# A change to a kernel

A Trainium2 kernel in raw Bass. Each change is traced through the code before it is run; then its result is given, and at the end why.

## The inputs

From the reference program:

~~~python
kernel_name = 'mk_xattn_seq_d1_seqx_r2_0bd140'
~~~

The reference program's inputs, by name, type and shape:

~~~text
x: float32 [16, 512, 512]
ctx_1024: float32 [16, 512, 512]
mask_BxSxS2_ik1: int32 [16, 512, 512]
L0_xattn_Wq: float32 [512, 512]
L0_xattn_bq: float32 [512]
L0_xattn_Wk: float32 [512, 512]
L0_xattn_bk: float32 [512]
L0_xattn_Wv: float32 [512, 512]
L0_xattn_bv: float32 [512]
L0_xattn_Wo: float32 [512, 512]
L0_xattn_bo: float32 [512]
L0_xattn_ln_g: float32 [512]
L0_xattn_ln_b: float32 [512]
~~~

## The kernel

This version passes the check below. Parts that the changes do not touch are left out, as marked.

~~~python
from contextlib import ExitStack
import concourse.bass as bass
from concourse import mybir
FP32 = mybir.dt.float32
FP32R = mybir.dt.float32r
BF16 = mybir.dt.bfloat16
INT32 = mybir.dt.int32
ALU = mybir.AluOpType
ACT = mybir.ActivationFunctionType
AX = mybir.AxisListType
NB = 16
L = 512
H = 512
P = 128
NH = 16
D = H // NH
HG = P // D
NG = NH // HG
NC = L // P
NK = H // P
EPS = 1e-5
SCALE = float(D) ** -0.5
MASKED = float(2 ** 60)
ROOT = float(2 ** 30)
LOWEST = -3.0e38
FULL = 16
UPS = NG * NC
UNITS = NB * UPS
GROUPS = NB * NG
LOOK = 6
START = -15
END = UNITS + 2
LAST = GROUPS - 1
SS, PS, CS, VS, WS = 3, 3, 4, 4, 2
MADE = 2 * NG
AWAKE = {-12: 9, -10: 4, -9: 4, -8: 4, -7: 4, -6: 4}
KEPT = 4
STACKED = 3 * FULL
ROWS_IN = 2 * FULL
class Plan:
    SLOT = {0: ("V", 0, 3), 1: ("O", -1, 0), 2: ("O", -1, 1), 3: ("O", -1, 2), 4: ("O", -1, 3),
            5: ("K", 1, 0), 6: ("Q", 1, 0), 7: ("Q", 1, 1), 8: ("K", 1, 1), 9: ("K", 1, 2),
            10: ("Q", 1, 2), 11: ("Q", 1, 3), 12: ("K", 1, 3), 13: ("V", 1, 0),
            14: ("V", 1, 1), 15: ("V", 1, 2)}
    FIRST_CASTS = {-15: ((0, 0), (0, 1)), -14: ((0, 2), (0, 3)), -13: ((1, 0), (1, 1)),
                   -12: ((1, 2), (1, 3))}
    CASTS = {14: ((1, 0),), 15: ((1, 1),), 0: ((1, 2), (1, 3)), 3: ((0, 0), (0, 1)),
             4: ((0, 2), (0, 3))}
    SPLITS = {1: ((1, 0), (1, 1), (1, 2), (1, 3)), 4: ((0, 0), (0, 1)), 5: ((0, 2), (0, 3))}
    BY_VECTOR = (8, 9, 10)
    MASKS = {13: 0, 14: 1, 15: 2, 1: 3}
    MAKE = {-7: ("K", 0, 2), -6: ("Q", 0, 2), -5: ("Q", 0, 3), -4: ("K", 0, 3)}
    LOADED = (4, 4, 8, 5)
    BIASED = (None, None, 6, 3)
    INVERSE, NORMED, SCALED = (3, 3, 3, 4), (4, 4, 4, 8), (7, 7, 6, 9)
    def __init__(self):
        self.at, self.no, self.qk, self.v, self.o, self.unit = {}, {}, {}, {}, {}, {}
        self.qk_list = []
        for y in range(START, END):
            kind, seq, n = self.SLOT[y % UPS]
            seq += y // UPS
            if not 0 <= seq < NB or y >= UNITS:
                continue
            tile = (kind, seq, n)
            self.at[y], self.unit[tile] = tile, y
            self.no[tile] = len(self.no)
            if kind in "QK":
                self.qk[tile] = len(self.qk_list)
                self.qk_list.append(tile)
            else:
                kinds = self.v if kind == "V" else self.o
                kinds[tile] = len(kinds)
        self.second_bank = [tile for tile, n in self.no.items() if n % 2 and n < 10]
        for n in range(NC):
            self.o["O", NB - 1, n] = NC * (NB - 1) + n
        self.ring = {}
        for y in range(START, END):
            for item in (self.score(y, 0), self.score(y, 1), self.score(y, 2), self.score(y, 3),
                         self.mask(y), self.sums(y)):
                if item:
                    self.ring[item] = len(self.ring)
    def score(self, y, h):
        a = y + LOOK
        return ("A", a // NC, a % NC, h) if 0 <= a < UNITS else None
    def sums(self, y):
        g, k = divmod(y - 4, NC)
        return ("S", g) if k == 0 and 0 <= g < GROUPS else None
    def stack_group(self, y):
        g, k = divmod(y + 8, NC)
        return g if k == 0 and 0 <= g < GROUPS else None
    def mask(self, y):
        s, kc = (y + 3) // UPS, self.MASKS.get(y % UPS)
        return ("M", s, kc) if kc is not None and 0 <= s < NB else None
    def casts(self, y, when):
        if y in self.FIRST_CASTS:
            return [(0, use, t) for use, t in self.FIRST_CASTS[y]]
        seq = y // UPS + (2 if y % UPS > 8 else 1)
        return [(seq, use, t) for use, t in when.get(y % UPS, ())] if 0 < seq < NB else []
    def by_vector(self, tile):
        y = self.unit[tile]
        return y > 0 and y % UPS in self.BY_VECTOR
    def rows_ahead(self, y, leads):
        return [self.at[y + lead] for n, lead in enumerate(leads)
                if lead and self.at.get(y + lead, "-")[0] == "O" and self.at[y + lead][2] == n]
    def rows_due(self, y, lags):
        return [self.at[y - lag] for n, lag in enumerate(lags)
                if self.at.get(y - lag, "-")[0] == "O" and self.at[y - lag][2] == n]
    def max_group(self, y):
        g, k = divmod(y + 2, NC)
        return g if k == 0 and 0 <= g < GROUPS else None
    def tile(self, y):
        return self.at.get(y)
    def before(self, tile):
        same = [y for t, y in self.unit.items() if y < self.unit[tile]
                and (t in self.second_bank) == (tile in self.second_bank)]
        return self.at[max(same)] if same else None
PLAN = Plan()
def cast_no(seq, use, t):
    return 2 * NK * seq + NK * (1 - use if seq else use) + t
def xattn_program(nc, x, xT, cT, mask, WqT, WkT, WvT, WoT, bq, bk, bv, bo, ln_g, ln_b, out):
    w_scratch = nc.dram_tensor("w_scratch", (2 * NG, P, 2, NK, P), FP32, kind="Internal").ap()
    stack_scratch = nc.dram_tensor("stack_scratch", (2, KEPT, 2, P, L), FP32, kind="Internal").ap()
    max_scratch = nc.dram_tensor("max_scratch", (2, HG, 2, HG, NC, D), FP32, kind="Internal").ap()
    with ExitStack() as ctx:
        def sb(name, shape, dt=FP32):
            return ctx.enter_context(nc.sbuf_tensor(name, shape, dt))
        def banks(name, n):
            return ctx.enter_context(nc.psum_tensor(name, [P, n, L], FP32))
        with ExitStack() as landed:
            def land(name, shape):
                return landed.enter_context(nc.sbuf_tensor(name, shape, FP32))
            c_raw, x_raw = land("c_raw", [P, NK, L]), land("x_raw", [P, NK, L])
            wo_raw = land("wo_raw", [P, NK, H])
            mask_raw = land("mask_raw", [P, CS, L]), land("mask_raw2", [P, CS, L])
            bv_all = land("bv_all", [P, NG, P])
        c_lo, x_lo = sb("c_lo", [P, NK, L], FP32R), sb("x_lo", [P, NK, L], FP32R)
        wo_lo = sb("wo_lo", [P, NK, H], FP32R)
# ... lines 138 to 155 left out
        bo_all = sb("bo_all", [P, H])
# ... lines 157 to 171 left out
        proj_bank = banks("proj_bank", 1)
        def sem(name):
            return ctx.enter_context(nc.semaphore(name))
# ... lines 175 to 182 left out
        bv_wide = sem("bv_wide")
        bv_wo = sem("bv_wo")
        bo_ready = sem("bo_ready")
# ... lines 186 to 193 left out
        hi_out, lo_out, v_out, o_out = sem("hi_out"), sem("lo_out"), sem("v_out"), sem("o_out")
# ... lines 195 to 201 left out
        halves_kept, minus_ones = sem("halves_kept"), sem("minus_ones")
# ... lines 203 to 217 left out
        def landing(use, t):
            if use < 2:
                return (c_raw, x_raw)[use][:, t]
            return mask_raw[t % 2][:, 2 + t // 2].bitcast(INT32)
        wk_raw = probs[:, 0].rearrange("p t (n c) -> p t n c", n=NG)
        wq_raw = probs[:, 1].rearrange("p t (n c) -> p t n c", n=NG)
        def by_tile(t):
            return t.rearrange("p n (t c) -> p t n c", t=NK).bitcast(FP32R)
        def make_weights(eng, ops, tile):
            i = PLAN.qk[tile]
            src = (wq_raw if tile[0] == "Q" else wk_raw)[:, :, tile[2]]
            if i >= WS:
                eng.wait_ge(proj_done, PLAN.no[PLAN.qk_list[i - WS]] + 1)
            if i:
                eng.wait_ge(first_lo, i)
            ops.tensor_copy(w_tile[:, i % WS, 0], src).then_inc(first_hi, 1)
            eng.wait_ge(first_hi, i + 1)
            ops.tensor_tensor(w_tile[:, i % WS, 1], src, w_tile[:, i % WS, 0].bitcast(FP32),
                              ALU.subtract).then_inc(first_lo, 1)
        def last_bank(n):
            other = 1 - PLAN.ring["S", LAST] % 2
            return (proj_bank[:, 0], ring[:, other], exp_banks[:, 2], exp_banks[:, 3])[n]
        def bank(tile):
            return (ctx_bank if tile in PLAN.second_bank else proj_bank)[:, 0]
        block = ctx.enter_context(nc.Block())
        @block.sync
        def _(sp):
            def load_weight(w, dst, done):
                sp.dma_start(dst, w.rearrange("(t p) n -> p t n", p=P)).then_inc(done, FULL)
            def load_input(seq, use, tiles=range(NC)):
                if use == 0 and seq:
                    sp.wait_ge(proj_done, PLAN.no["V", seq - 1, NC - 1] + 1)
                elif use == 1 and seq:
                    sp.wait_ge(proj_done, PLAN.no["Q", seq - 1, NG - 1] + 1)
                elif seq >= 2:
                    sp.wait_ge(proj_done, PLAN.no["O", seq - 2, NC - 1] + 1)
                elif seq:
                    sp.wait_ge(wk_scratch, 2 * FULL)
                for t in tiles:
                    sp.dma_start(landing(use, t),
                                 (cT, xT, mask)[use][seq, t * P:(t + 1) * P, :]).then_inc(
                                     in_loaded[use][t], FULL)
            def scratch(w, parts, split, done):
                sp.wait_ge(split, 2)
                for part in range(2):
                    sp.dma_start(w_scratch[w * NG:(w + 1) * NG, :, part].rearrange("n p t c -> p n (t c)"),
                                 parts[part]).then_inc(done, FULL)
            def load_weights(tile):
                i = PLAN.qk[tile]
                if i < MADE:
                    return
                sp.wait_ge(proj_done, PLAN.no[PLAN.qk_list[i - WS]] + 1)
                sp.wait_ge(wk_scratch if tile[0] == "K" else wq_scratch, 2 * FULL)
                w = (0 if tile[0] == "K" else NG) + tile[2]
                sp.dma_start(w_tile[:, i % WS].bitcast(FP32), w_scratch[w]).then_inc(
                    w_loaded[i % WS], FULL)
            def load_row(tile):
                n = PLAN.o[tile]
                if n >= NC:
                    sp.wait_ge(rows_stored[n % NC], FULL * (n // NC))
                else:
                    sp.wait_ge(wq_scratch, 2 * FULL)
                sp.dma_start(rows[:, n % NC], x[tile[1], tile[2] * P:(tile[2] + 1) * P, :]).then_inc(
                    rows_loaded[n % NC], FULL)
            def store_row(tile):
                n = PLAN.o[tile]
                sp.wait_ge(row_done, n + 1)
                sp.dma_start(out[tile[1], tile[2] * P:(tile[2] + 1) * P, :], rows[:, n % NC]
                             ).then_inc(rows_stored[n % NC], FULL)
            load_weight(WkT, probs[:, 0], wk_loaded)
            load_input(0, 0)
            load_weight(WqT, probs[:, 1], wq_loaded)
            load_input(0, 1)
            for dst, src in ((bk_s, bk), (bq_s, bq)):
                sp.dma_start(dst[:, :], src).then_inc(qk_bias_loaded, FULL)
            load_weight(WvT, probs[:, 2], wv_loaded)
            load_input(0, 2)
            def keep_halves(tile):
                g, i = tile[1] * NG + tile[2], PLAN.qk[tile]
                done = (q_stacked if tile[0] == "Q" else k_stacked)
                if g >= KEPT:
                    sp.wait_ge(done[(g - KEPT) % SS], STACKED * ((g - KEPT) // SS + 1))
                kept = stack_scratch[0 if tile[0] == "Q" else 1, g % KEPT]
                sp.wait_ge(hi_out, i + 1)
                sp.dma_start(kept[0], qk_hi[:, :].bitcast(FP32)).then_inc(halves_kept, FULL)
                sp.wait_ge(lo_out, i + 1)
                sp.dma_start(kept[1], qk_lo[:, :].bitcast(FP32)).then_inc(halves_kept, FULL)
            def stack(kind, g):
                if g >= SS:
                    sp.wait_ge(scored, 2 * NC * (g - SS + 1))
                sp.wait_ge(halves_kept, 2 * FULL * (PLAN.qk[kind, g // NG, g % NG] + 1))
                dst, done = (q_stack, q_stacked) if kind == "Q" else (k_stack, k_stacked)
                kept = stack_scratch[0 if kind == "Q" else 1, g % KEPT]
                for part, src in enumerate((0, 1, 0) if kind == "Q" else (0, 0, 1)):
                    sp.dma_start(
                        dst[part * D:(part + 1) * D, g % SS * HG:(g % SS + 1) * HG, :].bitcast(FP32),
                        kept[src].rearrange("(h d) n -> d h n", d=D)).then_inc(done[g % SS], FULL)
            def store_maxes(g):
                sp.wait_ge(max_turned, g + 1)
                if g >= 2:
                    sp.wait_ge(max_loaded[(g - 2) % SS], ROWS_IN * ((g - 2) // SS + 1))
                if g >= SS:
                    sp.wait_ge(scored, 2 * NC * (g - SS + 1))
                sp.dma_start(max_scratch[g % 2].rearrange("b a h c i -> (b a h c) i"),
                             max_turns[:, :]).then_inc(max_stored, FULL)
            def load_maxes(g):
                sp.wait_ge(max_stored, FULL * (g + 1))
                for part in range(2):
                    row = q_stack[3 * D + part:3 * D + part + 1, g % SS * HG:(g % SS + 1) * HG, :]
                    sp.dma_start(
                        row.bitcast(FP32).rearrange("p h (c b i) -> p (h c) b i", c=NC, b=HG),
                        max_scratch[g % 2, :, part:part + 1].rearrange("b a h c i -> a (h c) b i")
                    ).then_inc(max_loaded[g % SS], FULL)
            for y in range(START, END):
                if PLAN.stack_group(y):
                    stack("Q", PLAN.stack_group(y))
                if PLAN.max_group(y) is not None:
                    store_maxes(PLAN.max_group(y))
                tile = PLAN.tile(y + 1)
                if tile and tile[0] in "QK":
                    load_weights(tile)
                tile = PLAN.tile(y - 1)
                if tile and tile[0] in "QK":
                    keep_halves(tile)
                    if PLAN.qk[tile] < 2:
                        stack(tile[0], 0)
                if PLAN.max_group(y) is not None:
                    load_maxes(PLAN.max_group(y))
                if PLAN.stack_group(y + 1):
                    stack("K", PLAN.stack_group(y + 1))
                if y == -1:
                    scratch(1, (total[:, :, :], rows[:, :, :]), wq_split, wq_scratch)
                if y == 0:
                    scratch(0, (ctx_hi[:, :].bitcast(FP32), ctx_lo[:, :].bitcast(FP32)), wk_split,
                            wk_scratch)
                for tile in PLAN.rows_ahead(y, PLAN.LOADED):
                    load_row(tile)
                seq, at = y // UPS + 1, y % UPS
                if at == 1 and 0 < seq < NB:
                    load_input(seq, 0)
                if at in range(6, 6 + NC) and 0 < seq < NB:
                    load_input(seq, 2, (at - 6,))
                if at == 13 and 0 <= seq < NB - 1:
                    load_input(seq + 1, 1)
                if y == 1:
                    load_weight(WoT, wo_raw[:, :, :], wo_loaded)
                    for dst, src in ((bv_s, bv), (bo_all, bo), (g_all, ln_g), (b_all, ln_b)):
                        sp.dma_start(dst[:, :], src).then_inc(consts_loaded, FULL)
                for tile in PLAN.rows_due(y - 1, PLAN.SCALED):
                    store_row(tile)
                if y == UNITS - 2:
                    for n in range(NC - 1):
                        load_row(("O", NB - 1, n))
            load_row(("O", NB - 1, NC - 1))
            for n in range(NC):
                store_row(("O", NB - 1, n))
            for n in range(NC):
                sp.wait_ge(rows_stored[n], FULL * NB)
        @block.gpsimd
        def _(pool):
            ident = total[:, 0, 0:P]
            nc.gpsimd.memset(ident, 0.0).then_inc(consts_made, 1)
            nc.gpsimd.memset(eps_t[:, :], EPS).then_inc(consts_made, 1)
            nc.gpsimd.memset(half_t[:, :], -0.5).then_inc(consts_made, 1)
            nc.gpsimd.memset(ones[:, :], 1.0).then_inc(consts_made, 1)
            nc.gpsimd.memset(masked_t[:, :], MASKED).then_inc(consts_made, 1)
            pool.wait_ge(consts_made, 5)
            nc.gpsimd.affine_select(out=ident, in_=ident, compare_op=ALU.not_equal,
                                    fill=1.0, base=0, pattern=[[-1, P]],
                                    channel_multiplier=1).then_inc(consts_made, 1)
            pool.wait_ge(consts_made, 6)
            nc.gpsimd.tensor_scalar(ident_bf[:, :], ident, -1.0, None,
                                    ALU.mult).then_inc(consts_made, 1)
            def split_lo(seq, use, t):
                hi, lo = ((c_hi, c_lo), (x_hi, x_lo))[use]
                pool.wait_ge(hi_split, cast_no(seq, use, t) + 1)
                nc.gpsimd.tensor_tensor(lo[:, t], landing(use, t), hi[:, t].bitcast(FP32),
                                        ALU.subtract).then_inc(lo_split, 1)
            def add_bias(tile):
                n = PLAN.o[tile]
                pool.wait_ge(bo_ready, 1)
                pool.wait_ge(rows_loaded[n % NC], FULL * (n // NC + 1))
                nc.gpsimd.tensor_tensor(rows[:, n % NC], rows[:, n % NC], bo_all[:, :],
                                        ALU.add).then_inc(row_biased, 1)
            def add_probs(g, k):
                u = g * NC + k
                pool.wait_ge(exps, 2 * u + 2)
                if k == 1:
                    if g >= 1:
                        pool.wait_ge(ring_filled, PLAN.ring["S", g - 1] + 1)
                    else:
                        pool.wait_ge(wq_scratch, 2 * FULL)
                    first = probs[:, (u - 1) % PS]
                else:
                    pool.wait_ge(adds, 4 * g + 1)
                    first = total[:, :, :]
                nc.gpsimd.tensor_tensor(total[:, :, :], first, probs[:, u % PS],
                                        ALU.add).then_inc(adds, 1)
            def add_half(g, wave):
                u = g * NC + 3
                heads = slice(2 - 2 * wave, 4 - 2 * wave)
                pool.wait_ge(exps, 2 * u + wave + 1)
                pool.wait_ge(adds, 4 * g + 2)
                nc.gpsimd.tensor_tensor(total[:, heads], total[:, heads], probs[:, u % PS, heads],
                                        ALU.add).then_inc(adds, 1)
            def split_max(g):
                pool.wait_ge(ring_free, PLAN.ring["A", g, NC - 1, HG - 1] + 1)
                if g >= 1:
                    pool.wait_ge(max_turned, g)
                nc.gpsimd.tensor_copy(max_parts[:, 0], maxes[:, g % 2]).then_inc(max_rounded, 1)
                pool.wait_ge(max_rounded, g + 1)
                nc.gpsimd.tensor_tensor(max_parts[:, 1], maxes[:, g % 2],
                                        max_parts[:, 0].bitcast(FP32),
                                        ALU.subtract).then_inc(max_split, 1)
            def inverse_deviation(tile):
# ... lines 433 to 437 left out
                nc.gpsimd.tensor_tensor(rstd[:, at], moments[:, n % NC, 1:2], eps_t[:, :],
                                        ALU.add).then_inc(eps_added, 1)
                pool.wait_ge(eps_added, n + 1)
                nc.gpsimd.tensor_tensor(rstd[:, at], rstd[:, at], half_t[:, :],
# ... lines 442 to 445 left out
            def scale_row(tile):
                n = PLAN.o[tile]
                pool.wait_ge(row_normed, n + 1)
                if n == 0:
                    pool.wait_ge(consts_loaded, 4 * FULL)
                nc.gpsimd.tensor_tensor(rows[:, n % NC], rows[:, n % NC], g_all[:, :],
                                        ALU.mult).then_inc(row_scaled, 1)
                pool.wait_ge(row_scaled, n + 1)
                nc.gpsimd.tensor_tensor(rows[:, n % NC], rows[:, n % NC], b_all[:, :],
                                        ALU.add).then_inc(row_done, 1)
            def low_weights(src, hi, lo, done):
                pool.wait_ge(done, 1)
                nc.gpsimd.tensor_tensor(lo, src, hi.bitcast(FP32), ALU.subtract).then_inc(done, 1)
            for y in range(START, END):
# ... lines 460 to 481 left out
                if y == 12:
                    pool.wait_ge(bv_wo, 1)
                    pool.wait_ge(wo_split, 1)
                    nc.gpsimd.tensor_tensor(wo_lo[:, :, :], wo_raw[:, :, :],
                                            wo_hi[:, :, :].bitcast(FP32),
                                            ALU.subtract).then_inc(wo_split, 1)
            for n in range(NC):
                m = PLAN.o["O", NB - 1, n]
                pool.wait_ge(bo_ready, 1)
                pool.wait_ge(rows_loaded[n], FULL * (m // NC + 1))
                nc.gpsimd.tensor_tensor(rows[:, n], rows[:, n], bo_all[:, :],
                                        ALU.add).then_inc(tail_biased, 1)
            for n in range(NC):
                inverse_deviation(("O", NB - 1, n))
        @block.scalar
        def _(act):
            def seed(u, wave):
                s, kc = u // UPS, u % NC
                if u % UPS < NC:
                    act.wait_ge(ring_free, PLAN.ring["M", s, kc] + 1)
                if u >= 1:
                    act.wait_ge(exps, 2 * u - 1 + wave)
                else:
                    act.wait_ge(banks_written, 1)
                nc.scalar.copy(exp_banks[:, 2 - 2 * wave:4 - 2 * wave, :],
                               biasT[:, kc:kc + 1, :].to_broadcast([P, 2, L])).then_inc(seeded, 1)
            def convert_mask(s, c):
                words = landing(2, c).bitcast(FP32)
                act.wait_ge(in_loaded[2][c], FULL * (s + 1))
                nc.scalar.activation(words, words.bitcast(INT32), ACT.Square,
                                     scale=ROOT).then_inc(mask_scaled, 1)
                act.wait_ge(mask_scaled, s * NC + c + 1)
                if s >= 1:
                    act.wait_ge(ring_free, PLAN.ring["A", s * NG - 1, c, HG - 1] + 1)
                    act.wait_ge(ring_filled, PLAN.ring["M", s - 1, NC - 1] + 1)
                nc.scalar.activation(bias[:, c], words, ACT.Relu, bias=masked_t[:, 0:1],
                                     scale=-1.0).then_inc(bias_ready, 1)
            def exp(u, wave):
# ... lines 520 to 523 left out
                if u >= PS and wave == 0:
                    g, kc = divmod(u - PS, NC)
                    act.wait_ge(ctx_mm, u - PS + (2 if g == LAST else 1))
                    if g == LAST:
                        pass
# ... lines 529 to 535 left out
            def evacuate(tile):
                kind, seq, n = tile
                act.wait_ge(proj_done, PLAN.no[tile] + 1)
                if kind == "V":
                    m = seq * NC + n
                    if m >= VS:
                        s, kc = divmod(m - VS, NC)
                        act.wait_ge(ctx_mm, s * UPS + 3 * NC + kc + 1)
                    nc.scalar.copy(v[:, m % VS], bank(tile)).then_inc(v_out, 1)
                else:
# ... lines 546 to 553 left out
            def normalise_row(tile):
                n = PLAN.o[tile]
                act.wait_ge(shift_ready, n + 1)
                nc.scalar.activation(rows[:, n % NC], rows[:, n % NC], ACT.Identity,
                                     bias=shift[:, n % NC:n % NC + 1],
                                     scale=rstd[:, n % NC:n % NC + 1]).then_inc(row_normed, 1)
            def cast(seq, use, t):
                act.wait_ge(in_loaded[use][t], FULL * (seq + 1))
                if seq:
                    act.wait_ge(proj_done, PLAN.no[("V", "Q")[use], seq - 1, NC - 1] + 1)
                nc.scalar.copy((c_hi, x_hi)[use][:, t], landing(use, t)).then_inc(hi_split, 1)
            act.wait_ge(consts_made, 5)
            nc.scalar.copy(warm[:, :], eps_t[:, :]).then_inc(table_loaded, 1)
            for y in range(START, END):
                for wave in range(2):
# ... lines 569 to 572 left out
                    tile = PLAN.tile(y - 1)
                    if wave == 0 and tile and tile[0] != "O" and not PLAN.by_vector(tile):
# ... lines 575 to 586 left out
                for c in PLAN.casts(y, PLAN.CASTS):
                    cast(*c)
                for tile in PLAN.rows_due(y, PLAN.NORMED):
                    normalise_row(tile)
                s, c = divmod(y + 8, UPS)
                if c < NC and 0 <= s < NB:
                    convert_mask(s, c)
            for n in range(NC):
                normalise_row(("O", NB - 1, n))
        @block.vector
        def _(dve):
            def split(src, hi, lo, done):
                nc.vector.tensor_copy(hi, src).then_inc(done, 1)
                dve.wait_ge(done, 1)
                nc.vector.tensor_tensor(lo, src, hi.bitcast(FP32), ALU.subtract).then_inc(done, 1)
            nc.vector.memset(k_stack[3 * D:3 * D + 2, :, :].bitcast(FP32),
                             -1.0).then_inc(minus_ones, 1)
            dve.wait_ge(wk_loaded, FULL)
            make_weights(dve, nc.vector, ("K", 0, 0))
            dve.wait_ge(wq_loaded, FULL)
            nc.vector.tensor_scalar(probs[:, 1], probs[:, 1], SCALE, None,
                                    ALU.mult).then_inc(wq_scaled, 1)
            dve.wait_ge(wq_scaled, 1)
            make_weights(dve, nc.vector, ("Q", 0, 0))
            dve.wait_ge(qk_bias_loaded, 2 * FULL)
            nc.vector.tensor_scalar(bq_s[:, :], bq_s[:, :], SCALE, None,
                                    ALU.mult).then_inc(bq_scaled, 1)
            def prologue(y):
                if y == -9:
                    make_weights(dve, nc.vector, ("Q", 0, 1))
                if y == -8:
                    make_weights(dve, nc.vector, ("K", 0, 1))
                if y == -7:
                    dve.wait_ge(wv_loaded, FULL)
                    split(probs[:, 2], wv_hi[:, :, :], wv_lo[:, :, :], wv_split)
                if y == 3:
                    dve.wait_ge(consts_loaded, 4 * FULL)
                    dve.wait_ge(halves_kept, 2 * FULL * MADE)
                    nc.vector.tensor_copy(bv_all[:, :, :], bv_s[:, :].unsqueeze(2).to_broadcast(
                        [P, NG, P])).then_inc(bv_wide, 1)
            def row_max(y, h):
                item = PLAN.score(y, h)
                if not item:
                    return
                _, g, c, _ = item
                n = PLAN.ring[item]
                dve.wait_ge(ring_filled, n + 1)
                if g % NG == 0:
                    dve.wait_ge(bias_ready, g // NG * NC + c + 1)
                if g >= 2 and c == 0 and h == 0:
                    dve.wait_ge(max_split, g - 1)
                nc.vector.tensor_tensor_reduce(
                    out=ring[:, n % 2], in0=ring[:, n % 2], in1=bias[:, c], scale=1.0,
                    scalar=LOWEST, op0=ALU.subtract, op1=ALU.max,
                    accum_out=maxes[:, g % 2, h, c:c + 1]).then_inc(ring_free, 1)
            def turn_max(g):
                dve.wait_ge(max_split, g + 1)
                if g >= 1:
                    dve.wait_ge(max_stored, FULL * g)
                nc.vector.transpose(max_turns[:, :], max_parts[:, :, :, :].rearrange(
                    "p a h c -> p (a h c)").bitcast(FP32)).then_inc(max_turned, 1)
            def bias_output(tile):
                m = PLAN.o[tile]
                dve.wait_ge(proj_done, PLAN.no[tile] + 1)
                nc.vector.tensor_tensor(proj_bank[:, 0], proj_bank[:, 0], bo_all[:, :],
                                        ALU.add).then_inc(o_biased, 1)
            def finish_tile(tile):
                kind, seq, n = tile
                b_ = (bq_s if kind == "Q" else bk_s)[:, n:n + 1]
                if kind == "O":
# ... lines 657 to 660 left out
                    else:
                        dve.wait_ge(proj_done, PLAN.no[tile] + 1)
                        dve.wait_ge(row_biased, 2 * seq + n - 1)
                    nc.vector.tensor_tensor(rows[:, n], proj_bank[:, 0], rows[:, n],
                                            ALU.add).then_inc(o_out, 1)
                    return
                if kind == "V":
                    return
                i = PLAN.qk[tile]
                if PLAN.by_vector(tile):
                    dve.wait_ge(proj_done, PLAN.no[tile] + 1)
                    dve.wait_ge(halves_kept, 2 * FULL * i)
                    nc.vector.tensor_scalar(qk_hi[:, :], proj_bank[:, 0], b_, None,
                                            ALU.add).then_inc(hi_out, 1)
                dve.wait_ge(hi_out, i + 1)
                nc.vector.scalar_tensor_tensor(
                    out=qk_lo[:, :], in0=bank(tile), scalar=b_, in1=qk_hi[:, :].bitcast(FP32),
                    op0=ALU.add, op1=ALU.subtract).then_inc(lo_out, 1)
            def turn_sums(g):
                n = PLAN.ring["S", g]
                dve.wait_ge(ring_filled, n + 1)
                if g >= 1:
                    dve.wait_ge(ctx_split, g)
                nc.vector.transpose(recipT[:, :, :].rearrange("p a q -> p (a q)"),
                                    ring[:, n % 2]).then_inc(ring_free, 1)
            def invert_sums(g):
                dve.wait_ge(ring_free, PLAN.ring["S", g] + 1)
                nc.vector.reciprocal(recip[:, :], recipT[:, :, :].rearrange(
                    "p a (b i) -> p (a b) i", i=D)[:, :, 0]).then_inc(sums_recip, 1)
            def widen_recip(g):
                dve.wait_ge(sums_recip, g + 1)
                nc.vector.transpose(
                    recipT[:, :, :].rearrange("p a (b i) -> p (a b) i", i=D),
                    recip[:, :].unsqueeze(2).to_broadcast([P, L // D, D])).then_inc(recip_wide, 1)
            def normalise_ctx(g):
                dve.wait_ge(recip_wide, g + 1)
                recip_all = recipT[:, :, :].rearrange("p a q -> p (a q)")
                nc.vector.tensor_tensor(recip_all, ctx_bank[:, 0], recip_all,
                                        ALU.mult).then_inc(normed, 1)
            def split_ctx(g):
                dve.wait_ge(normed, g + 1)
                if g < CS:
                    dve.wait_ge(wk_scratch, 2 * FULL)
                else:
                    dve.wait_ge(proj_done, PLAN.no["O", g // NG - 1, NC - 1] + 1)
                if g % NG >= 2:
                    dve.wait_ge(bias_ready, NC * min(g // NG + 2, NB))
                normed_ctx = recipT[:, :, :].rearrange("p a q -> p (a q)")
                nc.vector.tensor_copy(ctx_hi[:, g % CS], normed_ctx).then_inc(ctx_rounded, 1)
                dve.wait_ge(ctx_rounded, g + 1)
                nc.vector.tensor_tensor(ctx_lo[:, g % CS], normed_ctx,
                                        ctx_hi[:, g % CS].bitcast(FP32),
                                        ALU.subtract).then_inc(ctx_split, 1)
            def copy_mask(s, kc):
                n = PLAN.ring["M", s, kc]
                dve.wait_ge(ring_filled, n + 1)
                if s >= 1:
                    dve.wait_ge(seeded, 2 * (s * UPS - NC + kc) + 2)
                nc.vector.tensor_copy(biasT[:, kc], ring[:, n % 2]).then_inc(ring_free, 1)
            def row_statistics(tile):
                n = PLAN.o[tile]
                dve.wait_ge(o_out, n + 1)
                nc.vector.bn_stats(stats[:, n % NC], rows[:, n % NC]).then_inc(row_stats, 1)
            def row_aggregate(tile):
                n = PLAN.o[tile]
                dve.wait_ge(row_stats, n + 1)
                if n >= NC:
                    dve.wait_ge(shift_ready, n - NC + 1)
                nc.vector.bn_aggr(moments[:, n % NC], stats[:, n % NC]).then_inc(row_moments, 1)
            for y in range(START, END):
                prologue(y)
                if PLAN.max_group(y) is not None:
                    turn_max(PLAN.max_group(y))
                row_max(y, 0)
                row_max(y, 1)
                tile = PLAN.tile(y - 1)
                ring_wanted = PLAN.sums(y) or PLAN.mask(y)
                if tile and tile[0] == "O" and tile[2] < 2:
                    bias_output(tile)
                if ring_wanted or y < 0:
                    row_max(y, 2)
                if tile and y >= 0:
                    finish_tile(tile)
                if not ring_wanted and y >= 0:
                    row_max(y, 2)
                row_max(y, 3)
                if tile and y < 0:
                    finish_tile(tile)
                if PLAN.mask(y):
                    copy_mask(*PLAN.mask(y)[1:])
                if PLAN.sums(y):
                    turn_sums(PLAN.sums(y)[1])
                    invert_sums(PLAN.sums(y)[1])
                    widen_recip(PLAN.sums(y)[1])
                    normalise_ctx(PLAN.sums(y)[1])
                    if PLAN.sums(y)[1] == LAST:
                        split_ctx(LAST)
                if tile and tile[0] == "O":
                    row_statistics(tile)
                tile = PLAN.tile(y - 2)
                if tile and tile[0] == "O":
                    row_aggregate(tile)
                if PLAN.sums(y - 1) and PLAN.sums(y - 1)[1] < LAST:
                    split_ctx(PLAN.sums(y - 1)[1])
                if y == 5:
                    dve.wait_ge(bv_wo, 1)
                    nc.vector.tensor_tensor(bo_all[:, :], proj_bank[:, 0], bo_all[:, :],
                                            ALU.add).then_inc(bo_ready, 1)
            def finish_last(n):
                tile, m = ("O", NB - 1, n), PLAN.o["O", NB - 1, n]
                dve.wait_ge(tail_done, n + 1)
                dve.wait_ge(tail_biased, n + 1)
                nc.vector.tensor_tensor(rows[:, n], last_bank(n), rows[:, n],
                                        ALU.add).then_inc(o_out, 1)
                row_statistics(tile)
                row_aggregate(tile)
            def scale_last(n):
                m = PLAN.o["O", NB - 1, n]
                dve.wait_ge(row_normed, m + 1)
                nc.vector.tensor_tensor(rows[:, n], rows[:, n], g_all[:, :],
                                        ALU.mult).then_inc(row_scaled, 1)
                dve.wait_ge(row_scaled, m + 1)
                nc.vector.tensor_tensor(rows[:, n], rows[:, n], b_all[:, :],
                                        ALU.add).then_inc(row_done, 1)
            for n in range(NC):
                finish_last(n)
                if n:
                    scale_last(n - 1)
            scale_last(NC - 1)
        @block.tensor
        def _(pe):
            pe.wait_ge(consts_made, 7)
            def keep_awake(count):
                pe.wait_ge(hi_split, 1)
                for b in range(count):
                    mm = nc.tensor.matmul(exp_banks[:, b % HG], c_hi[:, 0, 0:P], c_hi[:, 0],
                                          start=True, stop=True)
                return mm
            def output_bias():
                pe.wait_ge(v_out, NC)
                pe.wait_ge(wo_loaded, FULL)
                pe.wait_ge(bv_wide, 1)
                for t in range(NK):
                    mm = nc.tensor.matmul(proj_bank[:, 0], bv_all[:, t], wo_raw[:, t],
                                          start=t == 0, stop=t == NK - 1)
                mm.then_inc(bv_wo, 1)
            def score(y, h):
                item = PLAN.score(y, h)
                if not item:
                    return
                _, g, c, _ = item
                n = PLAN.ring[item]
                if n >= 2:
                    pe.wait_ge(ring_free, n - 1)
                if c == 0 and h == 0:
                    pe.wait_ge(q_stacked[g % SS], STACKED * (g // SS + 1))
                    pe.wait_ge(k_stacked[g % SS], STACKED * (g // SS + 1))
                at = g % SS * HG + h
                nc.tensor.matmul(ring[:, n % 2], q_stack[0:3 * D, at, c * P:(c + 1) * P],
                                 k_stack[0:3 * D, at, :], start=True,
                                 stop=True).then_inc(ring_filled, 1)
            def shifted_scores(u, wave):
                if not 0 <= u < UNITS:
# ... lines 824 to 830 left out
                for h in (2 - 2 * wave, 3 - 2 * wave):
                    at = g % SS * HG + h
                    mm = nc.tensor.matmul(exp_banks[:, h],
                                          k_stack[0:3 * D + 2, at, kc * P:(kc + 1) * P],
                                          q_stack[0:3 * D + 2, at, :], start=False, stop=True,
                                          skip_group_check=True)
                mm.then_inc(scored, 1)
            def context(u):
                g, kc = divmod(u, NC)
                m = g // NG * NC + kc
                pe.wait_ge(exps, 2 * u + 2)
                if kc == 0:
                    pe.wait_ge(*((normed, g) if g else (v_out, PLAN.v[PLAN.second_bank[-1]] + 1)))
                if g % NG == 0:
                    pe.wait_ge(v_out, m + 1)
                for h in range(HG):
                    col = (g % NG * HG + h) * D
                    mm = nc.tensor.matmul(ctx_bank[h * D:(h + 1) * D, 0], v[:, m % VS, col:col + D],
                                          probs[:, u % PS, h], start=kc == 0, stop=kc == NC - 1)
                mm.then_inc(ctx_mm, 1)
            def sum_last(u):
                n = PLAN.ring["S", LAST]
                if u % NC == 0:
                    pe.wait_ge(ring_free, n - 1)
                for h in range(HG):
                    mm = nc.tensor.matmul(ring[h * D:(h + 1) * D, n % 2], ones[:, :],
                                          probs[:, u % PS, h], start=u % NC == 0,
                                          stop=u % NC == NC - 1)
                if u % NC == NC - 1:
                    mm.then_inc(ring_filled, 1)
            def sum_probs(g):
                n = PLAN.ring["S", g]
                pe.wait_ge(adds, 4 * g + 4)
                pe.wait_ge(ring_free, n - 1)
                for h in range(HG):
                    mm = nc.tensor.matmul(ring[h * D:(h + 1) * D, n % 2], ones[:, :], total[:, h],
                                          start=True, stop=True)
                mm.then_inc(ring_filled, 1)
            def turn_mask(s, kc):
                n = PLAN.ring["M", s, kc]
                pe.wait_ge(bias_ready, (s + 1) * NC)
                pe.wait_ge(ring_free, n - 1)
                for c in range(NC):
                    mm = nc.tensor.matmul(ring[:, n % 2, c * P:(c + 1) * P],
                                          bias[:, c, kc * P:(kc + 1) * P], ident_bf[:, :],
                                          start=True, stop=True)
                mm.then_inc(ring_filled, 1)
            def output_parts(seq, n, t):
                at, cols = (seq * NG + t) % CS, slice(n * P, (n + 1) * P)
                return [(ctx_hi[:, at, cols], wo_hi[:, t]), (ctx_lo[:, at, cols], wo_hi[:, t]),
                        (ctx_hi[:, at, cols], wo_lo[:, t])]
            def projection(tile, half):
                kind, seq, n = tile
                cols = slice(n * P, (n + 1) * P)
                if half == 0:
                    b = PLAN.before(tile)
                    if b:
                        if b[0] in "QK":
                            pe.wait_ge(lo_out, PLAN.qk[b] + 1)
                        else:
                            pe.wait_ge(v_out if b[0] == "V" else o_out,
                                       (PLAN.v if b[0] == "V" else PLAN.o)[b] + 1)
                    if kind in "QK":
                        i = PLAN.qk[tile]
                        if i < MADE:
                            pe.wait_ge(first_lo, i + 1)
                        else:
                            pe.wait_ge(w_loaded[i % WS], FULL * ((i - MADE) // WS + 1))
                    if kind == "O":
                        pe.wait_ge(ctx_split, seq * NG + 2)
                        if seq == 0:
                            pe.wait_ge(wo_split, 2)
                    elif kind == "V" and seq == 0:
                        pe.wait_ge(wv_split, 2)
                    elif n == 0:
                        pe.wait_ge(hi_split, cast_no(seq, kind == "Q", NK - 1) + 1)
                    if tile == ("K", 1, 0):
                        pe.wait_ge(bo_ready, 1)
                elif kind == "O":
                    pe.wait_ge(ctx_split, (seq + 1) * NG)
                elif n == 0 and kind in "QK":
                    pe.wait_ge(lo_split, cast_no(seq, kind == "Q", NK - 1) + 1)
                parts = []
                for t in range(NK):
                    if kind == "O":
                        parts += output_parts(seq, n, t)
                    elif kind == "V":
                        parts += [(c_hi[:, t, cols], wv_hi[:, t]), (c_lo[:, t, cols], wv_hi[:, t]),
                                  (c_hi[:, t, cols], wv_lo[:, t])]
                    else:
                        hi, lo = (x_hi, x_lo) if kind == "Q" else (c_hi, c_lo)
                        wh, wl = w_tile[:, i_of(tile), 0, t], w_tile[:, i_of(tile), 1, t]
                        parts += [(wh, hi[:, t]), (wl, hi[:, t]), (wh, lo[:, t])]
                if n == 0 and kind in "QK":
                    parts = [p for m, p in enumerate(parts) if m % 3 < 2] + parts[2::3]
                middle = len(parts) // 2 - len(parts) // 12
                for m in range(*((0, middle) if half == 0 else (middle, len(parts)))):
                    a, b = parts[m]
                    mm = nc.tensor.matmul(bank(tile), a, b, start=m == 0,
                                          stop=m == len(parts) - 1)
                if half:
                    mm.then_inc(proj_done, 1)
            def i_of(tile):
                return PLAN.qk[tile] % WS
            def last_output(n, t):
                if n == 0 and t == 0:
                    pe.wait_ge(ctx_split, LAST)
                    pe.wait_ge(o_out, PLAN.o["O", NB - 2, NC - 1] + 1)
                if n == 1 and t == 0:
                    pe.wait_ge(ring_free, PLAN.ring["S", LAST - 1] + 1)
                if n >= 2 and t == 0:
                    pe.wait_ge(exps, 2 * UNITS)
                if n == 0 and t == NK - 1:
                    pe.wait_ge(ctx_split, GROUPS)
                for m, (a, b) in enumerate(output_parts(NB - 1, n, t)):
                    mm = nc.tensor.matmul(last_bank(n), a, b, start=t == 0 and m == 0,
                                          stop=t == NK - 1 and m == 2)
                if t == NK - 1:
                    mm.then_inc(tail_done, 1)
            for y in range(START, END):
                if y < 0 and PLAN.tile(y - 1):
                    projection(PLAN.tile(y - 1), 1)
                if y in AWAKE:
                    mm = keep_awake(AWAKE[y])
                    if y == max(AWAKE):
                        mm.then_inc(banks_written, 1)
                shifted_scores(y, 0)
                score(y, 0)
                score(y, 1)
                if y >= 0 and PLAN.tile(y - 1):
                    projection(PLAN.tile(y - 1), 1)
                shifted_scores(y, 1)
                score(y, 2)
                score(y, 3)
                if 0 <= y - 1 < UNITS:
                    context(y - 1)
                if PLAN.mask(y):
                    turn_mask(*PLAN.mask(y)[1:])
                if PLAN.sums(y) and PLAN.sums(y)[1] < LAST:
                    sum_probs(PLAN.sums(y)[1])
                if y - 1 in range(UNITS - NC, UNITS):
                    sum_last(y - 1)
                if PLAN.tile(y):
                    projection(PLAN.tile(y), 0)
                if y == 4:
                    output_bias()
                if y - UNITS + 3 in (0, 1):
                    for t in range(NK - 1):
                        last_output(y - UNITS + 3, t)
            for t in range(NK - 1):
                last_output(2, t)
            last_output(0, NK - 1)
            last_output(1, NK - 1)
            last_output(2, NK - 1)
            for t in range(NK):
                last_output(3, t)
def kernel(x, ctx_1024, mask_BxSxS2_ik1, L0_xattn_Wq, L0_xattn_bq, L0_xattn_Wk, L0_xattn_bk,
           L0_xattn_Wv, L0_xattn_bv, L0_xattn_Wo, L0_xattn_bo, L0_xattn_ln_g, L0_xattn_ln_b):
    import numpy as np
    import concourse.bacc as bacc
    from concourse.bass_utils import run_bass_kernel_spmd
    def a(t):
        return np.asarray(t)
    def columns(t):
        return np.ascontiguousarray(a(t).reshape(NG, P).T)
    def everywhere(t):
        return np.ascontiguousarray(np.broadcast_to(a(t), (P, H)))
    ins = {
        "x_dram": np.ascontiguousarray(a(x)),
        "xT_dram": np.ascontiguousarray(a(x).transpose(0, 2, 1)),
        "cT_dram": np.ascontiguousarray(a(ctx_1024).transpose(0, 2, 1)),
        "mask_dram": np.ascontiguousarray(a(mask_BxSxS2_ik1)),
# ... lines 1003 to 1012 left out
    }
    nc = bacc.Bacc("TRN2", target_bir_lowering=False, num_devices=1)
    aps = [nc.dram_tensor(n, t.shape, mybir.dt.from_np(t.dtype), kind="ExternalInput").ap()
           for n, t in ins.items()]
    aps.append(nc.dram_tensor("out_dram", (NB, L, H), FP32, kind="ExternalOutput").ap())
# ... lines 1018 to 1021 left out
~~~

## The check

Each version is built for the chip and then run in the instruction-level simulator with its race detector on. The run must end, and the outputs must be finite and agree with the reference within bounds. A version can fail by a data race, a semaphore race, a deadlock, NaN or inf, wrong values, a read of memory that it has not written, or a refusal by the build. The simulator fills memory that was never written with NaN and refuses most reads of bytes that still belong to an earlier tile.

## Change 1, to the kernel above

~~~diff
--- before.py
+++ after.py
@@ -38,10 +38,11 @@
 STACKED = 3 * FULL
 ROWS_IN = 2 * FULL
 class Plan:
-    SLOT = {0: ("V", 0, 3), 1: ("O", -1, 0), 2: ("O", -1, 1), 3: ("O", -1, 2), 4: ("O", -1, 3),
-            5: ("K", 1, 0), 6: ("Q", 1, 0), 7: ("Q", 1, 1), 8: ("K", 1, 1), 9: ("K", 1, 2),
+    SLOT = {0: ("V", 0, 3), 1: ("O", -1, 0), 2: ("O", -1, 1), 3: ("O", -1, 2), 4: ("Q", 1, 0),
+            5: ("K", 1, 0), 6: ("O", -1, 3), 7: ("Q", 1, 1), 8: ("K", 1, 1), 9: ("K", 1, 2),
             10: ("Q", 1, 2), 11: ("Q", 1, 3), 12: ("K", 1, 3), 13: ("V", 1, 0),
             14: ("V", 1, 1), 15: ("V", 1, 2)}
+    FIRST_SLOT = {4: ("O", -1, 3), 5: ("K", 1, 0), 6: ("Q", 1, 0)}
     FIRST_CASTS = {-15: ((0, 0), (0, 1)), -14: ((0, 2), (0, 3)), -13: ((1, 0), (1, 1)),
                    -12: ((1, 2), (1, 3))}
     CASTS = {14: ((1, 0),), 15: ((1, 1),), 0: ((1, 2), (1, 3)), 3: ((0, 0), (0, 1)),
@@ -50,14 +51,15 @@
     BY_VECTOR = (8, 9, 10)
     MASKS = {13: 0, 14: 1, 15: 2, 1: 3}
     MAKE = {-7: ("K", 0, 2), -6: ("Q", 0, 2), -5: ("Q", 0, 3), -4: ("K", 0, 3)}
-    LOADED = (4, 4, 8, 5)
-    BIASED = (None, None, 6, 3)
-    INVERSE, NORMED, SCALED = (3, 3, 3, 4), (4, 4, 4, 8), (7, 7, 6, 9)
+    LOADED = (4, 4, 5, 7)
+    BIASED = (None, None, 3, 6)
+    INVERSE, NORMED, SCALED = (3, 3, 5, 6), (4, 4, 5, 6), (7, 7, 9, 7)
     def __init__(self):
         self.at, self.no, self.qk, self.v, self.o, self.unit = {}, {}, {}, {}, {}, {}
         self.qk_list = []
         for y in range(START, END):
-            kind, seq, n = self.SLOT[y % UPS]
+            kind, seq, n = (self.FIRST_SLOT if y < 0 and y % UPS in self.FIRST_SLOT
+                            else self.SLOT)[y % UPS]
             seq += y // UPS
             if not 0 <= seq < NB or y >= UNITS:
                 continue
@@ -343,6 +345,9 @@
                         stack(tile[0], 0)
                 if PLAN.max_group(y) is not None:
                     load_maxes(PLAN.max_group(y))
+                seq, at = y // UPS + 1, y % UPS
+                if at == 7 and 0 < seq < NB:
+                    load_input(seq, 2)
                 if PLAN.stack_group(y + 1):
                     stack("K", PLAN.stack_group(y + 1))
                 if y == -1:
@@ -352,11 +357,8 @@
                             wk_scratch)
                 for tile in PLAN.rows_ahead(y, PLAN.LOADED):
                     load_row(tile)
-                seq, at = y // UPS + 1, y % UPS
                 if at == 1 and 0 < seq < NB:
                     load_input(seq, 0)
-                if at in range(6, 6 + NC) and 0 < seq < NB:
-                    load_input(seq, 2, (at - 6,))
                 if at == 13 and 0 <= seq < NB - 1:
                     load_input(seq + 1, 1)
                 if y == 1:
@@ -624,6 +626,10 @@
                     dve.wait_ge(halves_kept, 2 * FULL * MADE)
                     nc.vector.tensor_copy(bv_all[:, :, :], bv_s[:, :].unsqueeze(2).to_broadcast(
                         [P, NG, P])).then_inc(bv_wide, 1)
+                if y == 4:
+                    dve.wait_ge(bv_wo, 1)
+                    nc.vector.tensor_tensor(bo_all[:, :], proj_bank[:, 0], bo_all[:, :],
+                                            ALU.add).then_inc(bo_ready, 1)
             def row_max(y, h):
                 item = PLAN.score(y, h)
                 if not item:
@@ -760,12 +766,11 @@
                 tile = PLAN.tile(y - 2)
                 if tile and tile[0] == "O":
                     row_aggregate(tile)
-                if PLAN.sums(y - 1) and PLAN.sums(y - 1)[1] < LAST:
-                    split_ctx(PLAN.sums(y - 1)[1])
-                if y == 5:
-                    dve.wait_ge(bv_wo, 1)
-                    nc.vector.tensor_tensor(bo_all[:, :], proj_bank[:, 0], bo_all[:, :],
-                                            ALU.add).then_inc(bo_ready, 1)
+                for lag, first in ((1, False), (3, True)):
+                    if PLAN.sums(y - lag):
+                        g = PLAN.sums(y - lag)[1]
+                        if g < LAST and (g % NG == 0) == first:
+                            split_ctx(g)
             def finish_last(n):
                 tile, m = ("O", NB - 1, n), PLAN.o["O", NB - 1, n]
                 dve.wait_ge(tail_done, n + 1)
@@ -904,7 +909,7 @@
                         pe.wait_ge(wv_split, 2)
                     elif n == 0:
                         pe.wait_ge(hi_split, cast_no(seq, kind == "Q", NK - 1) + 1)
-                    if tile == ("K", 1, 0):
+                    if tile == ("Q", 1, 0):
                         pe.wait_ge(bo_ready, 1)
                 elif kind == "O":
                     pe.wait_ge(ctx_split, (seq + 1) * NG)
@@ -972,7 +977,7 @@
                     sum_last(y - 1)
                 if PLAN.tile(y):
                     projection(PLAN.tile(y), 0)
-                if y == 4:
+                if y == 3:
                     output_bias()
                 if y - UNITS + 3 in (0, 1):
                     for t in range(NK - 1):
~~~

### Trace

1. Hunks in order.
- `SLOT`: Q 0 moves from slot 6 to 4 and O 3 from slot 4 to 6, with K 0 still at 5. `FIRST_SLOT` keeps the old order for y < 0.
- `LOADED`, `BIASED`, `INVERSE`, `NORMED`, `SCALED`: new leads and lags for O 2 and O 3, touching `rows`, `moments`, `shift`.
- sync: the mask load becomes one call of four tiles at slot 7, ahead of `stack("K")`.
- vector: the `bo_all` add moves from the end of y=5 to `prologue(4)`. `split_ctx` for g%4==0 runs 3 units after its sums instead of 1.
- tensor: the `bo_ready` wait moves to ("Q",1,0), and `output_bias` moves from y=4 to y=3.

2. Numbering. y=-12 gives ("O",-2,3), which is skipped; y=-11 is K00 and y=-10 is Q00, as before. So `no` 0..11 and `second_bank` (odd `no` below 10) are unchanged, and the eight made weights keep their order. Next, Q10 at y=4 has qk 8 and K10 at y=5 has qk 9. O tiles appear at 17, 18, 19, 22, so `PLAN.o` stays ascending. Every indexed count follows from these tables.

3. Weights. Q10, i=8, loads at SP y=3 after `proj_done` of qk 6 and `wq_scratch` 32, which is issued at y=-1. K10 loads at y=4 after `wk_scratch`, issued at y=0. Slot 7 (i=10) loads at y=6 and needs Q10 done, which PE finishes at y=5. Slot 8 (i=11) loads at y=7 and needs K10, done at y=6. No circular wait appears.

4. Are Q's inputs ready at slot 4? `cast_no(1,1,3)+1` = 12. The x casts run at y=-2, -1, 0, 0 and reach 12. Half 0 takes 5 of 12 parts, all using hi. Half 1 at y=5 waits `lo_split` 12, and the x splits are at slot 1. K still needs 16, with casts at slots 3 and 4 and splits at 4 and 5. Ready.

5. Startup use of `proj_bank`. PE y=3 ends with `output_bias`: it waits `v_out` 4 (V03 is evacuated about y=1), `wo_loaded` (issued at y=1), and `bv_wide` (vector `prologue(3)`). That prologue waits `consts_loaded` 64 and `halves_kept` 256; the eighth tile, K03 at y=-4, is kept at SP y=-3. Then `prologue(4)` waits `bv_wo`, reads the bank and raises `bo_ready`. PE's Q10 at the end of y=4 waits for it, and no projection lies between. PE's y=3 needs only vector work of y=3 or earlier. If `bv_all` shares bytes with the half buffers, the next writer of those follows `proj_done` of Q10, later on PE than `output_bias`. Matmuls complete in program order according to the Trainium skill's TensorE page, so this is ordered.

6. Halves and stacks. Q10 is kept at SP y=5 and K10 at y=6. `stack("K",4)` at y=7 waits `halves_kept` 320, and the O tile adds no keep there. `stack("Q",4)` at y=8 waits 288, already passed, before Q11's keep. Can a later DMA fill an earlier count? At 320 nothing later has been issued. The scratch reuse wait for g=8 at y=21 is `q_stacked[1]` >= 96; g=7's stack at y=20 first waited `scored` 40, meaning group 4 was already consumed. So 96 is not met by mixed increments. The unseen part of `evacuate` cannot be quoted.

7. Delayed split. For g=4, sums come at y=20, so the new split is at y=23. It waits `proj_done` of ("O",0,3): unit 22, finished by PE's half 1 at y=23. Is `recipT` intact for three units? Its next writer is `turn_sums(5)` at y=24, after `ctx_split` 5 and later in vector order. PE context waits `normed`, not the split. PE's half 1 of O 3 waits `ctx_split` 4, supplied at y=17, so PE does not wait on the delayed split. g=0 splits at y=7 behind `wk_scratch`. g=60 splits at 247, g=61 at 249, g=62 at 253; `last_output` needs 63, reached at 253. Increments stay ascending.

8. Mask load. At y=7, seq=1 waits `wk_scratch`; at y=23, seq=2 waits `proj_done` of ("O",0,3), which PE reaches at y=23 after scores whose group was stacked long before. SP stalls there, but `stack("K",8)` next needs `scored` 48, also a y=23 value. Slot 8's weights are requested earlier in the same SP iteration, so PE can go on. The `landing` expression uses planes 2 and 3 of the two mask tensors. If those alias `ctx_hi` and `ctx_lo`, O 3 was their last reader and is waited for. The next writer is `split_ctx(6)` at y=29, waiting `bias_ready` 12. Conversions at slots 8..11 wait on each tile's `in_loaded[2][c]`. At y=231 seq is 15; at 247 seq is 16 and skipped, so all masks load once. `seq, at` stay defined for the later tests.

9. Bank handover. PE's Q at slot 4 waits `o_out` of O 2; vector finishes that before `turn_sums` at slot 4. O 3 at slot 6 waits K's `lo_out`. Q 1 at slot 7 waits O 3's `o_out`, which vector gives at slot 7 before its later split. All closed by `before(tile)`.

10. Row pipeline. Loads of O 0..3 are at slots 13, 14, 14, 15; biases of O 2 then O 3 at slot 0, matching `row_biased` 2*seq+1 and 2*seq+2. Aggregates are at 3, 4, 5, 8; inverses at 4, 5, 8, 12; normalising at 5, 6, 8, 12; scaling at 8, 9, 12, 13; stores at 9, 10, 13, 14. Each count ascends and each consumer is at or after its producer. Row 2's store at 13 precedes its reload at 14; row 3's at 14 precedes 15. Both are also behind `rows_stored`.

11. The tail. O(14,3) is unit 246: aggregate 248, inverse and normalise 252, scale 253, store 254. SP's store at y=254 comes before its final `load_row` calls. Pool's tail adds come after its scaling, so vector's increments of `row_scaled` and `row_done` follow Pool's through `tail_biased`. `proj_bank` is free for `last_output(0)` at 253 by the `o_out` wait for that same tile.

12. Weighing. No unordered access or cycle was found, and values and operand shapes are unchanged. The riskiest new access is the four-tile mask DMA at slot 7 beside O 3's late reads; `sp.wait_ge(proj_done, PLAN.no["O", seq - 2, NC - 1] + 1)` closes it. The similar overwrite of context slot 0 is closed by the `proj_done` wait in `split_ctx`. The remaining doubt is in omitted lines of `evacuate`, `finish_tile` and the Pool loop. The forecast is a pass.

Verdict before the run: it passes the check (chance of passing: 88 in 100).

### Result

The version passed the check. It also gave the right result on a Trainium2 chip.

## Why change 1 passed

A near version failed with a data race:

~~~text
PsumBankConflict: PSUM bank conflict (core 0): Activation READ(proj_bank) and the earlier PE WRITE(proj_bank) both use PSUM bank 7, partitions 0-31, and nothing orders them: the earlier instruction is PE instruction #322 and engine Activation is only synchronized with PE instructions through #313.
Prior Instruction I-13955 :  PE Matmult wait:S[bv_wide]>=1 out=[dt.float32@proj_bank_set:[[512, 128], [1, 512]]] in=[dt.float32@wo_raw_set:[[2048, 128], [1, 512]], dt.float32@bv_all_set:[[512, 128], [1, 128]]] start_tensor_calc=True stop_tensor_calc=False tile_size=(128, 128) tile_position=(0, 0) 
[cut]
~~~

From that version to this one (the hunks that bear on the fault; 4 others are left out):

~~~diff
--- before.py
+++ after.py
@@ -627,5 +627,5 @@
                     nc.vector.tensor_copy(bv_all[:, :, :], bv_s[:, :].unsqueeze(2).to_broadcast(
                         [P, NG, P])).then_inc(bv_wide, 1)
-                if y == 7:
+                if y == 4:
                     dve.wait_ge(bv_wo, 1)
                     nc.vector.tensor_tensor(bo_all[:, :], proj_bank[:, 0], bo_all[:, :],
@@ -907,5 +910,5 @@
                     elif n == 0:
                         pe.wait_ge(hi_split, cast_no(seq, kind == "Q", NK - 1) + 1)
-                    if tile == ("Q", 1, 1):
+                    if tile == ("Q", 1, 0):
                         pe.wait_ge(bo_ready, 1)
                 elif kind == "O":
@@ -975,5 +978,5 @@
                 if PLAN.tile(y):
                     projection(PLAN.tile(y), 0)
-                if y == 6:
+                if y == 3:
                     output_bias()
                 if y - UNITS + 3 in (0, 1):
~~~

The easiest place to break was the unguarded bank handover into `output_bias`. It overwrites `proj_bank` without calling `before(tile)`; its own waits are `pe.wait_ge(v_out, NC)`, `wo_loaded` and `bv_wide`.

At `if y == 3:` the last tile in that bank is ("V",0,3), unit 0. `v_out` 4 means its copy has left the bank. Vector then reads the bias product in `prologue(4)`. `if tile == ("Q", 1, 0): pe.wait_ge(bo_ready, 1)` holds back the next projection until that read is done.

The near version ran `output_bias` at y == 6, just after the second half of ("K",1,0), also in `proj_bank`. `v_out` 4 was long met and no wait named `hi_out` or `lo_out`. The scalar engine was still due to evacuate that K tile. The message shows this: an Activation read of `proj_bank`, bank 7, against the PE Matmult reading `wo_raw_set` and `bv_all_set`, with Activation synchronized only through #313 and the write at #322. That the read is K's evacuation is likely; the message does not name its tile.

The deciding rule comes from the message and agrees with the Trainium skill's PSUM page: accesses by two engines to one bank and quadrant must be ordered. The conflict is a hardware error there; the near version on a chip: not run.

The trace in hindsight. The forecast was right. Step 5 decided it: it found `v_out` 4 before the bias matmuls, no projection between them and Vector's read, and `bo_ready` before Q10. It did not say that `v_out` would stop protecting the bank once a Q or K tile came first, and step 12 named the mask DMA as riskiest instead. Recounts agree: cast counts 12 and 16, `halves_kept` 256, 288 and 320, `scored` 40 and 48, splits at 23, 247, 249 and 253. Step 10's Pool slots rest on the left-out Pool loop, and step 5's scalar timing on partly left-out code. The pass settles those doubts for the simulator; the chip run gave the right result.

To carry over. When a one-off matmul group is moved to another place in a projection schedule, find the last tile written to its PSUM bank there and check that the group's own waits cover that tile's evacuation, then that the next tile waits for the group's reader.
